# A change to a kernel

A Trainium2 kernel in raw Bass. Each change is traced through the code before it is run; then its result is given, and at the end why.

## The inputs

From the reference program:

~~~python
kernel_name = 'mk_xattn_ffn_d2_seqx_r2_1b20c8'
~~~

The reference program's inputs, by name, type and shape:

~~~text
x: float32 [8, 512, 512]
ctx_1024: float32 [8, 120, 512]
L0_xattn_Wq: float32 [512, 512]
L0_xattn_bq: float32 [512]
L0_xattn_Wk: float32 [512, 512]
L0_xattn_bk: float32 [512]
L0_xattn_Wv: float32 [512, 512]
L0_xattn_bv: float32 [512]
L0_ffn_rhs: float32 [512, 512]
L1_xattn_w_q: float32 [512, 512]
L1_xattn_w_k: float32 [512, 512]
L1_xattn_w_v: float32 [512, 512]
L1_xattn_w_o: float32 [512, 512]
L1_ffn_gate_w: float32 [9, 512]
L1_ffn_dyn_gate_w: float32 [8, 256, 512]
L1_ffn_dyn_up_w: float32 [8, 256, 512]
L1_ffn_dyn_down_w: float32 [8, 512, 256]
L1_ffn_sh_gate_w: float32 [1, 1024, 512]
L1_ffn_sh_up_w: float32 [1, 1024, 512]
L1_ffn_sh_down_w: float32 [1, 512, 1024]
~~~

## The kernel

This version passes the check below. Parts that the changes do not touch are left out, as marked.

~~~python
import concourse.bass as bass
from concourse import mybir
from contextlib import ExitStack
import math
f32 = mybir.dt.float32
f16 = mybir.dt.float16
bf16 = mybir.dt.bfloat16
u32 = mybir.dt.uint32
ALU = mybir.AluOpType
ACT = mybir.ActivationFunctionType
AX = mybir.AxisListType
P = 128
B, S, D = 8, 512, 512
J = 120
T = B * S
NT = T // P
# ... lines 17 to 19 left out
HEADS, DH = 16, 32
HC = P // DH
E = 8
IE, IS = 256, 1024
CAP = 640
# ... lines 25 to 27 left out
CT = CAP // P
# ... lines 29 to 36 left out
def need(eng, sem, n):
    if isinstance(n, int) and n <= 0:
        return
    if isinstance(sem, Again):
        sem, n = sem.handle, sem.reached + n
    eng.wait_ge(sem, n)
class Again:
    def __init__(self, handle, reached):
        self.handle, self.reached = handle, reached
# ... lines 46 to 52 left out
class Scope:
# ... lines 54 to 56 left out
    def sb(self, name, shape, dt=f32):
        return self.ctx.enter_context(self.nc.sbuf_tensor(self.stage + name, shape, dt))
    def ps(self, name, shape, dt=f32):
        return self.ctx.enter_context(self.nc.psum_tensor(self.stage + name, shape, dt))
    def sem(self, name):
        handle = self.nc.alloc_semaphore(self.stage + name)
        Scope.semaphores.append(handle)
        return handle
# ... lines 65 to 72 left out
        last = pe.matmul(out, lhs(a, k), rhs(b, k), start=n == 0, stop=n == len(terms) - 1)
# ... lines 74 to 91 left out
    def before(self, dve, u, read=None):
# ... lines 93 to 112 left out
def front(g, io, m, banks):
    LEAD, LAG = 8, 7
    NH = JB // 2
    KN, QS = HC * KC * J, HC * KC * P // 2
# ... lines 117 to 131 left out
    rsum = m.sb("rsum", [P, 4, 1])
    rinv = m.sb("rinv", [P, 4, 1])
    pT = g.late(8 * D + 2 * J, [P, 2, 2, P], f16)
    lst = m.sb("lst", [P, 4, 6])
# ... lines 136 to 140 left out
    scale = m.sb("scale", [P, 4, 1])
# ... lines 142 to 145 left out
    yq = g.late(7 * D, [P, D])
# ... lines 147 to 179 left out
    ctx_in, bias_in = [m.sem(f"ctx_in{n}") for n in range(2)], m.sem("bias_in")
# ... lines 181 to 185 left out
    b_hi, b_lo, b_prod, col_mm, col_ok, dot_ok, cb_hi, cb_lo = (
        m.sem(n) for n in ("b_hi", "b_lo", "b_prod", "col_mm", "col_ok", "dot_ok", "cb_hi", "cb_lo"))
    m_mm, m_hi, m_lo, b_mm, b_ok = (m.sem(n) for n in ("m_mm", "m_hi", "m_lo", "b_mm", "b_ok"))
    j_mm, j_f, j_hi, j_lo = (m.sem(n) for n in ("j_mm", "j_f", "j_hi", "j_lo"))
    id0, memsets, consts, rounds = m.sem("id0"), m.sem("memsets"), m.sem("consts"), m.sem("rounds")
    r_s1, r_s2, r_q, r_dg, r_mm, r_out, r_bc, r_b = (
        m.sem(n) for n in ("r_s1", "r_s2", "r_q", "r_dg", "r_mm", "r_out", "r_bc", "r_b"))
    k_out = m.sem("k_out")
    id16_ok = m.sem("id16_ok")
    zero_out = m.sem("zero_out")
# ... lines 196 to 209 left out
    def counted(kinds, n):
        return sum(kind in kinds for kind, _ in jobs[:n + 1])
# ... lines 212 to 231 left out
    def sync(sp):
        def half(n):
# ... lines 234 to 259 left out
        weight("L1_wqT")
        sp.wait_ge(memsets, 2)
        for n in range(CAP // P):
# ... lines 263 to 268 stand in the diff
            tiles(3 + n, slice(16 + 4 * n, 20 + 4 * n))
        for h in range(2):
            sp.wait_ge(j_hi, upto("k1", h))
            sp.wait_ge(j_lo, upto("k1", h))
            for b in range(TB * h, TB * h + TB):
                rows = io["k_rows"][b].rearrange("p q (k n) -> p (q k) n", k=KC)
                sp.dma_start(rows, g.k1[:, :, :, b * J:(b + 1) * J].rearrange("p q k n -> p (q k) n")).then_inc(k_out, 16)
        sp.wait_ge(k_out, 16 * B)
        packed_keys(sp, g, io, 0)
    def gpsimd(pool):
        pool.memset(g.ident[:, :], 0.0).then_inc(id0, 1)
        pool.memset(ones, 1.0).then_inc(memsets, 1)
        pool.memset(eps4[:, :], EPS).then_inc(consts, 1)
        pool.memset(half4[:, :], -0.5).then_inc(consts, 1)
        pool.memset(gain4[:, :], SC0 / WS).then_inc(consts, 1)
        pool.memset(g.half[:, :], -0.5).then_inc(consts, 1)
        pool.memset(g.eps[:, :], EPS).then_inc(consts, 1)
        pool.memset(g.one[:, :], 1.0).then_inc(consts, 1)
        pool.memset(g.ws[:, :], WS).then_inc(consts, 1)
        pool.wait_ge(id0, 1)
        pool.affine_select(out=g.ident[:, :], in_=g.ident[:, :], compare_op=ALU.not_equal, fill=1.0,
                           base=0, pattern=[[-1, P]], channel_multiplier=1).then_inc(id0, 1)
        pool.memset(yq[:, :], 0.0).then_inc(memsets, 1)
        pool.wait_ge(consts, 7)
# ... lines 293 to 301 left out
        def first_residual(u):
            if live(u):
                pool.wait_ge(a["y_ok"], u + 1)
                pool.tensor_tensor(g.x[:, u, :], g.x[:, u, :], y[:, u % 2], ALU.add).then_inc(a["x_new"], 1)
        def inverse_root(u):
            if live(u):
# ... lines 308 to 312 left out
                pool.tensor_tensor(lrstd[:, e], lve[:, e], g.half[:, 0:1], ALU.pow).then_inc(q["root"], 1)
        def row_scale(u):
            if live(u):
                e = u % 4
                pool.wait_ge(q["root"], u + 1)
                pool.wait_ge(q["scale"], u + 1)
                need(pool, q["y_ok"], u - 3)
                pool.tensor_tensor(ysc[:, e], scale[:, e], lrstd[:, e], ALU.mult).then_inc(q["ysc"], 1)
        def second_residual(u):
            if live(u):
                pool.wait_ge(q["y_ok"], u + 1)
                pool.tensor_tensor(g.x[:, u, :], g.x[:, u, :], yq[:, :], ALU.add).then_inc(q["x_new"], 1)
# ... lines 325 to 333 left out
    def scalar(act):
# ... lines 335 to 371 left out
        def job_high(n):
            kind, ix = jobs[n]
            rows, cols = shape(kind)
            hi = job_parts(kind, ix)[0]
# ... lines 376 to 461 left out
    def vector(dve):
# ... lines 463 to 493 left out
        def first_keys_low(mm):
            hi, lo = m0_parts(mm, 0)
# ... lines 496 to 535 left out
        def job_low(n):
            kind, ix = jobs[n]
            rows, cols = shape(kind)
            hi, lo = job_parts(kind, ix)
# ... lines 540 to 574 left out
        def maximum(u):
            if live(u):
                dve.wait_ge(a["sim"], u + 1)
                dve.tensor_reduce(nmax[:, u % 4], sim[:, u % 2], AX.X, ALU.max, negate=True).then_inc(a["max"], 1)
# ... lines 579 to 582 left out
        def inverse_sum(u):
            if live(u):
                dve.wait_ge(a["exp"], u + 1)
                need(dve, a["y_ok"], u - 3)
                dve.reciprocal(rinv[:, u % 4], rsum[:, u % 4]).then_inc(a["sum"], 1)
        def second_statistics(u):
            if live(u):
                dve.wait_ge(a["x_new"], u + 1)
                dve.bn_stats(lst[:, u % 4], g.x[:, u, :]).then_inc(q["stats"], 1)
        def second_aggregate(u):
            if live(u):
# ... lines 594 to 596 left out
                dve.bn_aggr(lmv[:, u % 4], lst[:, u % 4]).then_inc(q["aggr"], 1)
        def largest(u):
            if live(u):
                dve.wait_ge(q["xc"], u + 1)
                dve.tensor_reduce(amax[:, u % 4], xc[:, :], AX.X, ALU.max, apply_absolute_value=True).then_inc(q["amax"], 1)
        def row_scale(u):
            if live(u):
                dve.wait_ge(q["amax"], u + 1)
                need(dve, q["ysc"], u - 3)
                dve.tensor_scalar(scale[:, u % 4], amax[:, u % 4], 1e-12 * EPS ** 0.5, -1 / 127.0, ALU.max,
                                  ALU.mult).then_inc(q["scale"], 1)
        def inverse_scale(u):
            if live(u):
                dve.wait_ge(q["scale"], u + 1)
                need(dve, q["xr"], u - 3)
                dve.reciprocal(inv[:, u % 4], scale[:, u % 4]).then_inc(q["inv"], 1)
        def rescaled(u):
            if live(u):
# ... lines 615 to 621 stand in the diff
        def step(t):
            if -8 <= t < -4:
                first_keys_low(t + 8)
            if job_at(t - 1) is not None and jobs[job_at(t - 1)][0] == "v0":
# ... lines 626 to 672 left out
        dve.wait_ge(bias_in, 48)
        dve.tensor_copy(bsp[:, 0], bqk[:, :, :]).then_inc(b_hi, 1)
        dve.tensor_tensor(bprod[:, :], bqk[:, 0, :], bqk[:, 1, :], ALU.mult).then_inc(b_prod, 1)
        dve.wait_ge(b_hi, 1)
# ... lines 677 to 691 left out
    def tensor(pe):
        for half in range(2):
# ... lines 694 to 810 left out
        def outputs(u):
            if live(u):
                b = u // TB
                if u == 0:
                    pe.wait_ge(r_b, 1)
# ... lines 816 to 821 left out
        def integers_transposed(u):
            if live(u):
# ... lines 824 to 827 left out
                if u == 0:
                    pe.wait_ge(id16_ok, 1)
# ... lines 830 to 864 left out
                keys(ring[mm][:, 0:NH], mm, 0, 1).then_inc(m_mm, 1)
            yield from step(t)
        return step_first
# ... lines 868 to 874 stand in the diff
    done.a, done.q, done.j_mm, done.j_hi, done.j_lo, done.jobs = a, q, j_mm, j_hi, j_lo, counted(REAL, NJ - 1)
    return done
def tokens(eng, g, io, b, c, done):
    for i in range(TB):
        src = io["xt_tiles"][b * TB + i, :, :].rearrange("p (a n) -> p a n", n=P)
        eng.dma_start(g.xs[:, c, :, :, i * P:(i + 1) * P].rearrange("p q k n -> p (q k) n"), src).then_inc(done, 16)
def attention1(g, io, m, banks, f):
    LEAD, LAG = 6, 5
    PLACE = (1, 0, 2, 3)
    SM = 7 * D + KC * HC * J
# ... lines 885 to 891 left out
    rsum = g.early(SM + 2 * HEADS, [P, 2, HEADS])
# ... lines 893 to 916 left out
    def sync(sp):
        sp.wait_ge(f.j_mm, f.jobs)
        sp.dma_start(gwf[:, :, :], io["gwT"].rearrange("(k p) n -> p k n", p=P)).then_inc(gw_in, 16)
        def step(t):
            if live(t) and t % TB == 3:
                b = t // TB
                if b + 1 < B:
                    need(sp, c4["s_mm"], KC * TB * b)
                    if b == 0:
                        sp.wait_ge(f.a["exp"], NT)
                        sp.wait_ge(f.q["y_ok"], NT)
# ... lines 928 to 1001 left out
    def vector(dve):
# ... lines 1003 to 1073 left out
        def logits(u):
# ... lines 1075 to 1169 left out
    def tensor(pe):
# ... lines 1171 to 1246 left out
        def product(u, half):
            if not live(u):
                return
            if half == 0:
# ... lines 1251 to 1253 left out
                if u == 0:
                    pe.wait_ge(f.q["y_ok"], NT)
# ... lines 1256 to 1302 left out
    done = State()
    done.steps = range(-LEAD, NT + LAG)
    done.engines = sync, gpsimd, scalar, vector, tensor
    done.xs_in, done.w_lo, done.rows_out, done.gt_out = xs_in, w_lo, rows_out, gt_out
    done.q_mm, done.q_lo, done.xt_mm, done.y_mm, done.of, done.g_tr, done.g_lo, done.l_mm, done.l_ok = (
# ... lines 1308 to 1313 stand in the diff
BIG = 1e30
OFF = float(1 << 20)
class Route:
    def __init__(self, sem, g):
        word = [6 * D + IS // P * D]
        def sb(shape, dt=f32):
            tile = g.land(word[0], shape, dt)
            word[0] += math.prod(shape[1:]) // (2 if dt == bf16 else 1)
            return tile
        A = lambda name: sb([P, NT, E])
        V = lambda name: sb([P, NT, 1])
# ... lines 1325 to 1336 stand in the diff
        tri = sb([P, P], bf16)
# ... lines 1338 to 1376 stand in the diff
                act.activation(ex[:, :, :], diff[:, :, :], ACT.Exp, scale=-1 / WS).then_inc(exp_out.handle, 1)
            if unit == 2 * TOPK:
                for k in range(1, TOPK):
                    need(act, exp_in, TOPK + k)
                    act.activation(pk[k - 1][:, :, :], pk[k - 1][:, :, :], ACT.Exp, scale=1 / WS).then_inc(exp_out.handle, 1)
            if unit == 2 * TOPK + 5:
# ... lines 1383 to 1389 stand in the diff
        def counted_wait(pe):
            need(pe, counted, 1)
        def pieces(dve, bank):
            chained = [0]
            def link(ins):
                chained[0] += 1
                ins.then_inc(done.handle, 1)
                need(dve, done, chained[0])
# ... lines 1398 to 1404 stand in the diff
            link(ts(rev[:, :, :], erow[:, :, :], -1.0, float(E), ALU.mult, ALU.add))
            for k in range(TOPK):
                link(reduce(thr[k][:, :, :], sm[:, :, :], AX.X, ALU.max))
                link(tt(eq[:, :, :], sm[:, :, :], wide(thr[k]), ALU.is_equal))
                link(tt(pr[:, :, :], eq[:, :, :], rev[:, :, :], ALU.mult))
                link(reduce(mx[:, :, :], pr[:, :, :], AX.X, ALU.max))
# ... lines 1411 to 1416 left out
                ts(diff[:, :, :], fac[:, :, :], 0.0, None, ALU.max).then_inc(exp_in.handle, 1)
# ... lines 1418 to 1428 left out
            for k in range(1, TOPK):
                tt(pk[k - 1][:, :, :], thr[k][:, :, :], thr[0][:, :, :], ALU.subtract).then_inc(exp_in.handle, 1)
# ... lines 1431 to 1449 left out
            dve.tensor_copy(selb[:, :, :], sel[:, :, :]).then_inc(sel_ok.handle, 1)
# ... lines 1451 to 1454 left out
            dve.tensor_copy(counts[:, :, :, :], bank).then_inc(counted.handle, 1)
# ... lines 1456 to 1470 left out
            tt(full[:, :, :], full[:, :, :], mx[:, :, 0:1].to_broadcast([P, NT, E + 1]), ALU.subtract).then_inc(exp_in.handle, 1)
            yield
            need(dve, exp_out, 2 * TOPK)
            link(reduce(z[:, :, :], full[:, :, :], AX.X, ALU.add))
            link(reduce(sd[:, :, :], full[:, :, 0:E], AX.X, ALU.add))
            link(dve.reciprocal(z[:, :, :], z[:, :, :]))
            link(ts(z[:, :, :], z[:, :, :], 1 / (WS * HS), None, ALU.mult))
            link(tt(g.gsh[:, :, :], full[:, :, E:E + 1], z[:, :, :], ALU.mult))
            link(tt(sd[:, :, :], sd[:, :, :], z[:, :, :], ALU.mult))
# ... lines 1480 to 1499 stand in the diff
    sp.dma_start(to[:, 0:KC * IE].rearrange("p (k n) -> p k n", k=KC),
                 io["dyn_gT"][e, :, :].rearrange("(k p) n -> p k n", p=P)).then_inc(done.handle, 16)
    sp.dma_start(to[:, KC * IE:2 * KC * IE].rearrange("p (k n) -> p k n", k=KC),
                 io["dyn_uT"][e, :, :].rearrange("(k p) n -> p k n", p=P)).then_inc(done.handle, 16)
    sp.dma_start(to[:, 2 * KC * IE:WN].rearrange("p (k n) -> p k n", k=IE // P),
                 io["dyn_dT"][e, :, :].rearrange("(k p) n -> p k n", p=P)).then_inc(done.handle, 16)
def gather_rows(pool, g, io, e):
    for n in range(CT):
        pool.indirect_dma_start(
            out=g.ex_rows[:, e % 2, n, :], out_offset=None, in_=io["xn_rows"],
            in_offset=bass.IndirectOffsetOnAxis(ap=g.ex_slots[:, e * CT + n, 0:1], axis=0)).then_inc(g.ex_x_in[e % 2].handle, 16)
def shared(g, io, sem, banks, f, t):
    NC = IS // P
    HS2 = S // 2
    SEVEN = 3 * NC
# ... lines 1515 to 1526 left out
    c1, u2, u3, u4 = (g.old(30 * D + n * HS2, [P, HS2]) for n in range(4))
    tok = g.old(20 * D, [P, 2, 2, 4, 2, HS2], f16)
    t_raw, t_new = g.old(16 * D, [P, 2, S]), g.old(18 * D, [P, 4, HS2])
    ps_g, ps_u, ps_y = (banks[0], banks[2]), (banks[1], banks[3]), banks[4:8]
    part = [[b[:, n * HS2:(n + 1) * HS2] for b in banks[0:4]] for n in range(2)]
    s = {n: sem() for n in ("g_mm", "u_mm", "silu", "hf", "h_hi", "h_lo", "d_mm", "y_ok", "warm", "wd_hi", "wd_lo", "kept", "w0_hi", "w0_lo",
# ... lines 1533 to 1542 stand in the diff
        if b <= SEVEN // NC:
            need(eng, s["u_mm"], NC * b)
        else:
            need(eng, s["prod"], 7 * NC * b - 7 * SEVEN)
    def sync(sp):
        def step(b):
            if 0 <= b < B - 1:
# ... lines 1550 to 1555 stand in the diff
                    cs = slice(n * NC // 2, (n + 1) * NC // 2)
                    sp.dma_start(wd_raw[:, cs], down_rows[:, cs]).then_inc(wd_in[n].handle, 16)
                return
            if b >= 1:
                for i in range(TB):
                    need(sp, s["y_ok"], TB * (b - 1) + i + 1)
                    sp.dma_start(io["out"][bass.ds(((b - 1) * TB + i) * P, P), :], res[:, i]).then_inc(out_done.handle, 16)
            if b < B:
# ... lines 1564 to 1566 left out
                need(sp, out_done, 16 * TB * b)
                sp.dma_start(res[:, :, :], io["x_rows"][b * S:(b + 1) * S, :].rearrange("(i p) n -> p i n", p=P)) \
                    .then_inc(s["back"].handle, 16)
            if b == 0:
                for c in range(NC):
# ... lines 1572 to 1577 stand in the diff
        need(sp, t.xt_mm, NT)
        step(-1)
        yield
        for b in range(B + 1):
            step(b)
            yield "rows" if b == B - 1 else None
    def gpsimd(pool):
        need(pool, t.y_mm, NT)
        need(pool, t.o_mm, KC * NT)
        need(pool, t.l_mm, NT)
        need(pool, t.g_tr, NT)
# ... lines 1589 to 1598 stand in the diff
    def scalar(act):
        need(act, t.q_mm, NT)
        need(act, t.w_lo, B)
        act.activation(sg[:, 0, 0:1], g.half[:, 0:1], ACT.Silu).then_inc(s["warm"].handle, 1)
# ... lines 1603 to 1610 left out
        for v in range(SEVEN):
# ... lines 1612 to 1614 left out
            act.activation(sg[:, c % 2], ps_g[c % 2][:, :], ACT.Silu, scale=1 / WS).then_inc(s["silu"].handle, 1)
# ... lines 1616 to 1618 left out
            if v - 1 in SUMS_AT:
                n = SUMS_AT[v - 1]
                need(act, s["sums"], 5 * n + 4)
                act.activation(sums[:, 0, :, :, n * P:(n + 1) * P], s_new[:, :, :, :], ACT.Copy, scale=WS).then_inc(s["sums_hi"].handle, 1)
# ... lines 1623 to 1625 left out
            if b == 0:
# ... lines 1627 to 1629 left out
                act.activation(wd[:, 0, c], wd_raw[:, c], ACT.Copy, scale=WS).then_inc(s["wd_hi"].handle, 1)
            if b == 1 and c == 1:
                need(act, s["d_mm"], NC)
                need(act, s["wd_lo"], NC)
                for i in range(TB):
                    act.activation(kept[:, i], ps_y[i][:, :], ACT.Copy).then_inc(s["kept"].handle, 1)
            yield
        need(act, s["sums"], 5 * NC)
        for v in range(SEVEN, B * NC):
# ... lines 1639 to 1647 left out
            if b == B - 1 and c < 3:
                need(act, g.ex_w_in[0], 48)
                act.activation(g.ex_w0[:, 0, PARTS[c]], g.ex_raw[:, 0, PARTS[c]], ACT.Copy, scale=WS).then_inc(s["w0_hi"].handle, 1)
            need(act, s["mix"], 7 * w + 7)
            need(act, s["hf"], v - 1)
            act.activation(sg[:, c % 2], gate[:, :], ACT.Silu, scale=1 / WS).then_inc(s["silu"].handle, 1)
# ... lines 1654 to 1656 left out
    def vector(dve):
        pieces = routing.pieces(dve, bank)
        tt, stt = dve.tensor_tensor, dve.scalar_tensor_tensor
# ... lines 1660 to 1667 left out
        def token_sums(b):
            d = b % 2
            chained = [14 * (b - 3)]
            def link(ins):
                chained[0] += 1
                ins.then_inc(s["tok_new"].handle, 1)
                need(dve, s["tok_new"], chained[0])
# ... lines 1675 to 1694 left out
            def link(ins):
                nonlocal made
                made += 1
                ins.then_inc(s["sums"].handle, 1)
                need(dve, s["sums"], made)
# ... lines 1700 to 1718 left out
        for v in range(SEVEN):
# ... lines 1720 to 1724 left out
            stt(hf[:, c % 2], ps_u[c % 2][:, :], HS / WS, sg[:, c % 2], ALU.mult, ALU.mult).then_inc(s["hf"].handle, 1)
            yield
            low(v)
            if b == 0:
                need(dve, s["wd_hi"], c + 1)
                stt(wd[:, 1, c], wd_raw[:, c], WS, wd[:, 0, c], ALU.mult, ALU.subtract).then_inc(s["wd_lo"].handle, 1)
            if v == 2 * NC - 1:
                need(dve, s["kept"], TB)
                need(dve, s["back"], 16)
                for i in range(TB):
                    stt(res[:, i], kept[:, i], gsh[:, i, :], res[:, i], ALU.mult, ALU.add).then_inc(s["y_ok"].handle, 1)
# ... lines 1736 to 1750 left out
        for v in range(SEVEN, B * NC):
# ... lines 1752 to 1756 left out
            tt(u2[:, :], part[0][1], c1[:, :], ALU.add).then_inc(s["mix"].handle, 1)
            need(dve, s["prod"], 7 * w + 3)
            need(dve, s["mix"], 7 * w + 1)
            tt(u3[:, :], part[0][2], u2[:, :], ALU.add).then_inc(s["mix"].handle, 1)
# ... lines 1761 to 1763 left out
            tt(u4[:, :], part[0][3], u2[:, :], ALU.add).then_inc(s["mix"].handle, 1)
            need(dve, s["mix"], 7 * w + 2)
            need(dve, s["hf"], v)
            tt(up[:, HS2:S], part[0][3], u3[:, :], ALU.add).then_inc(s["mix"].handle, 1)
            ahead(b, c)
            if b == B - 1 and c < 3:
                need(dve, s["w0_hi"], c + 1)
                stt(g.ex_w0[:, 1, PARTS[c]], g.ex_raw[:, 0, PARTS[c]], WS, g.ex_w0[:, 0, PARTS[c]],
# ... lines 1772 to 1777 stand in the diff
            need(dve, s["prod"], 7 * w + 6)
            tt(up[:, 0:HS2], part[1][2], u3[:, :], ALU.add).then_inc(s["mix"].handle, 1)
            need(dve, s["prod"], 7 * w + 7)
            need(dve, s["mix"], 7 * w + 3)
            tt(gate[:, HS2:S], part[1][3], u4[:, :], ALU.add).then_inc(s["mix"].handle, 1)
# ... lines 1783 to 1787 left out
            stt(hf[:, c % 2], up[:, :], HS / WS, sg[:, c % 2], ALU.mult, ALU.mult).then_inc(s["hf"].handle, 1)
# ... lines 1789 to 1794 left out
    def tensor(pe):
# ... lines 1796 to 1819 left out
        for v in range(SEVEN):
# ... lines 1821 to 1835 left out
            if v == BORROW:
                routing.counted_wait(pe)
# ... lines 1838 to 1848 left out
        for v in range(SEVEN, B * NC):
# ... lines 1850 to 1861 left out
            else:
                need(pe, s["mix"], 7 * w - 2)
            product(part[0][0], lambda a, k: g.wgu[:, k, a, cs], lambda q, k: xT[:, d, q, k, left])
            if w == 0:
# ... lines 1866 to 1871 stand in the diff
            else:
                need(pe, s["mix"], 7 * w - 1)
            product(part[0][2], lambda a, k: sums[:, a, 2, k, cs], lambda q, k: tok[:, d, q, 2, k, :])
            if w == 0:
                need(pe, s["hf"], v)
# ... lines 1877 to 1882 stand in the diff
            need(pe, s["mix"], 7 * w + 2)
            product(part[1][2], lambda a, k: g.wgu[:, KC + 2 + k, a, cs], lambda q, k: tok[:, d, q, 3, k, :])
            need(pe, s["mix"], 7 * w + 4)
            product(part[1][3], lambda a, k: sums[:, a, 3, k, cs], lambda q, k: xT[:, d, q, 2 + k, right])
        for v in range(B * NC - 2, B * NC):
# ... lines 1888 to 1890 left out
    done = State()
    done.engines = sync, gpsimd, scalar, vector, tensor
    done.w0_hi, done.w0_lo, done.mix, done.y_ok = (s[n] for n in ("w0_hi", "w0_lo", "mix", "y_ok"))
    done.mixed = done.all_products = 7 * (B * NC - SEVEN)
    done.products = s["prod"]
    return done
def experts(g, io, sem, banks, f):
    TURNED = 2
    PARTED = slice(0, TURNED * P), slice(TURNED * P, CAP)
# ... lines 1900 to 1902 left out
    raw, xg, res, lst = g.ex_raw, g.ex_rows, g.ex_res, g.ex_slots
# ... lines 1904 to 1920 left out
    def slot(u, n):
# ... lines 1922 to 1926 left out
    def sync(sp):
        def rows_turned(u, c, n):
# ... lines 1929 to 1933 left out
            sp.dma_start_transpose(xT[:, c, :, :, n * P:(n + 1) * P].rearrange("p q k n -> p (q k) n"),
                                   halves[:, slot(u, n)].rearrange("p q n -> p (q n)")).then_inc(turned.handle, 16)
# ... lines 1936 to 1954 left out
    def gpsimd(pool):
        def step(e, d):
# ... lines 1957 to 1961 left out
            if ok(u):
                c = (d + 1) % 2
                need(pool, s["added"], 16 * CT * u)
                for n in range(CT):
                    need(pool, s["y_ok"], CT * u + n + 1)
                    pool.indirect_dma_start(
                        out=io["out"], out_offset=bass.IndirectOffsetOnAxis(ap=lst[:, u * CT + n, 0:1], axis=0),
                        in_=res[:, c, n, :], in_offset=None, compute_op=ALU.add).then_inc(s["added"].handle, 16)
# ... lines 1970 to 1976 left out
    def scalar(act):
        def silu(u, n):
# ... lines 1979 to 1982 left out
            act.activation(sg[:, n % 2, cols], ps_g[n % 2][:, cols], ACT.Silu, scale=1 / WS).then_inc(s["silu"].handle, 1)
# ... lines 1984 to 1989 left out
        def rows_high(u, c, n):
            if n >= TURNED:
                need(act, x_in[c], 16 * CT * (u // 2 + 1))
                slot_free(act, u, n)
                act.activation(halves[:, slot(u, n), 0], xg[:, c, n], ACT.Copy).then_inc(s["xt_hi"].handle, 1)
# ... lines 1995 to 1998 left out
            act.activation(xT[:, c, 0, :, n * P:(n + 1) * P], ps_x[n % 2][:, :, :], ACT.Copy).then_inc(s["xt_hi"].handle, 1)
        def output(u, c, i):
            need(act, s["y_mm"], CT * u + i + 1)
# ... lines 2002 to 2008 stand in the diff
                need(act, s["u_mm"], 4 * (u - 1))
            if n == 2:
                need(act, s["y_mm"], CT * (u - 1))
            act.activation(w[c][:, 0, PARTS[n]], raw[:, c, PARTS[n]], ACT.Copy, scale=WS).then_inc(s["w_hi"].handle, 1)
# ... lines 2013 to 2040 left out
    def vector(dve):
        def unit(u, d, n):
            v = 4 * u + n
            h, i = UNITS[n]
            cols, wide = PARTED[h], slice(0, width(h))
# ... lines 2046 to 2158 left out
def stages(nc, g, io):
    with ExitStack() as ctx:
        banks = [Scope(nc, ctx, "bank").ps(f"{n}", [P, D]) for n in range(8)]
        first = front(g, io, Scope(nc, ctx, "front"), banks)
        free = list(first.again)
        def sem():
            return Again(*free.pop())
# ... lines 2166 to 2176 stand in the diff
        def both(eng, n, join, after):
            begin = first.engines[n](eng)
            step, finish = second.engines[n](eng)
            behind = [(s, part) for s in second.steps for part in range(2)]
# ... lines 2181 to 2222 left out
def program(nc, io, out):
    Scope.semaphores = []
    with ExitStack() as ctx:
# ... lines 2226 to 2229 left out
        g.half = m.sb("half", [P, 1])
# ... lines 2231 to 2234 left out
        g.logits = m.sb("logits", [P, NT, E + 1])
# ... lines 2236 to 2239 left out
        half = g.wgu[:, 0:KC].rearrange("p k q n -> p (k q n)"), g.wgu[:, KC:2 * KC].rearrange("p k q n -> p (k q n)")
        g.m0 = half[0][:, 0:2 * KC * JB].rearrange("p (q k n) -> p q k n", q=2, k=KC)
        g.v0 = half[1][:, 0:2 * B * D].rearrange("p (q b n) -> p q b n", q=2, b=B)
        g.x_in = [m.sem(f"x_in{n}") for n in range(7)]
        g.keys_in = [m.sem(f"keys_in{n}") for n in range(2)]
        io = dict(io, out=out)
        io["xn_rows"] = nc.dram_tensor("xn_rows", [T + CAP, D], f32, kind="Internal").ap()
        io["x_rows"] = nc.dram_tensor("x_rows", [T, D], f32, kind="Internal").ap()
# ... lines 2248 to 2254 stand in the diff
            EARLY, LATE = KC * JB + KC * D, 9 * D
            land = a.sb("land", [P, 18 * D + KN + QN + EARLY + LATE])
            def view(region):
                def at(word, shape, dt=f32):
                    wide = dt in (f32, u32, mybir.dt.int32)
                    words = math.prod(shape[1:]) if wide else math.prod(shape[1:]) // 2
                    flat = region[:, word:word + words]
                    flat = flat if dt == f32 else flat.bitcast(dt)
# ... lines 2263 to 2280 left out
            g.queries = g.place[:, KN:KN + QN].bitcast(f16).rearrange("p (s r n) -> p s r n", s=2, r=HC)
            g.simb, g.rs = g.place[:, KN:KN + JB], g.place[:, 2 * D:3 * D]
            g.early, g.late = view(early), view(late)
            g.old = view(g.x[:, :, :].rearrange("p t n -> p (t n)"))
            g.ex_raw, g.ex_rows = g.land(6 * D, [P, 2, WN]), g.land(18 * D, [P, 2, CT, D])
# ... lines 2286 to 2291 stand in the diff
    import numpy as np
    c = np.ascontiguousarray
    def chunks(v):
        return c(v.reshape(KC, P).T)
# ... lines 2296 to 2315 left out
    io = {name: nc.dram_tensor("in_" + name, v.shape, mybir.dt.from_np(v.dtype), kind="ExternalInput").ap()
          for name, v in arrays.items()}
# ... lines 2318 to 2321 left out
~~~

## The check

Each version is built for the chip and then run in the instruction-level simulator with its race detector on. The run must end, and the outputs must be finite and agree with the reference within bounds. A version can fail by a data race, a semaphore race, a deadlock, NaN or inf, wrong values, a read of memory that it has not written, or a refusal by the build. The simulator fills memory that was never written with NaN and refuses most reads of bytes that still belong to an earlier tile.

## Change 1, to the kernel above

~~~diff
--- before.py
+++ after.py
@@ -263,6 +263,8 @@
             rows = slice(T + n * P, T + (n + 1) * P)
             sp.dma_start(io["xn_rows"][rows, :], yq).then_inc(zero_out, 16)
             sp.dma_start(io["out"][rows, :], yq).then_inc(zero_out, 16)
+        sp.dma_start(io["row_weights"][T * E:, :].rearrange("(p n) c -> p (n c)", p=P),
+                     yq[:, 0:CAP * E // P]).then_inc(zero_out, 16)
         for n, name in enumerate(("L1_wvT", "L1_wkT", "L1_wqT", "L1_woT")):
             sp.wait_ge(w_lo, splits_to(name))
             sp.wait_ge(w_hi, splits_to(name))
@@ -615,7 +617,7 @@
                 dve.wait_ge(q["y_mm"], u + 1)
                 dve.wait_ge(q["ysc"], u + 1)
                 if u == 0:
-                    dve.wait_ge(zero_out, 32 * (CAP // P))
+                    dve.wait_ge(zero_out, 32 * (CAP // P) + 16)
                 need(dve, q["x_new"], u)
                 dve.scalar_tensor_tensor(yq[:, :], ps_qy[:, :], ysc[:, u % 4], g.rs[:, :], ALU.mult,
                                          ALU.mult).then_inc(q["y_ok"], 1)
@@ -868,7 +870,8 @@
     done = State()
     done.steps = range(-LEAD, NT + LAG + 1)
     done.engines = sync, gpsimd, scalar, vector, tensor
-    done.again = [(x, 1) for x in (r_s2, r_bc, r_b, b_hi, b_lo, b_prod, col_mm, dot_ok, id16_ok)]
+    done.again = [(id0, 2), (consts, 7), (j_f, B), (bias_in, 48), (k_out, 16 * B), (zero_out, 16 * (2 * CT + 1))]
+    done.again += [(x, 1) for x in (r_s2, r_bc, r_b, b_hi, b_lo, b_prod, col_mm, dot_ok, id16_ok)]
     done.again += [(x, 2) for x in (r_s1, memsets, col_ok, row_sum, row_nb, b_mm, b_ok, ctx_hi, ctx_lo, rounds)]
     done.again += [(x, KC) for x in (r_q, r_dg, r_mm, r_out, cb_hi, cb_lo, row_c, wx_hi, wx_lo, g_mm, g_hi, g_lo, m_mm, m_hi, m_lo)]
     done.again += [(x, 16) for x in (*half_in, *loaded.values(), rhs_in, *ctx_in, *x_in)]
@@ -1308,6 +1311,14 @@
         s[n] for n in ("q_mm", "q_lo", "xt_mm", "y_mm", "of", "g_tr", "g_lo", "l_mm", "l_ok"))
     done.s_mm, done.exp, done.p_lo, done.o_mm = (c4[n] for n in ("s_mm", "exp", "p_lo", "o_mm"))
     return done
+LO = 32
+HI = CAP // LO
+EQ = P // LO
+WHOLE = 1.5 * 2.0 ** 23
+CONSTS = 9
+def high_of(m):
+    h, n = divmod(m, CT)
+    return n * (P // LO) + h
 TOPK = 4
 TOP_P = 0.75
 JITTER2 = 0.2
@@ -1325,12 +1336,12 @@
         sm, alive, absl, rev, eq, pr, diff, fac, ex, keep = (
             A(n) for n in ("sm", "alive", "absl", "rev", "eq", "pr", "diff", "fac", "ex", "keep"))
         oh = [A(f"oh{k}") for k in range(TOPK)]
-        rw, sel, pos, kept, wgt, slot = (A(n) for n in ("rw", "sel", "pos", "kept", "wgt", "slot"))
+        rw, sel, pos, kept, wgt = (A(n) for n in ("rw", "sel", "pos", "kept", "wgt"))
         cum0, cum1 = sm, absl
         thr = [V(f"thr{k}") for k in range(TOPK)]
         mult = [V(f"mult{k}") for k in range(TOPK)]
-        mx, athr, z, z8, csum, valid, rsum, sd, sk = (
-            V(n) for n in ("mx", "athr", "z", "z8", "csum", "valid", "rsum", "sd", "sk"))
+        mx, athr, z, z8, csum, valid, rsum, sd = (
+            V(n) for n in ("mx", "athr", "z", "z8", "csum", "valid", "rsum", "sd"))
         pk = [V(f"pk{k}") for k in range(1, TOPK)]
         full = sb([P, NT, E + 1])
         selb = sb([P, NT, E], bf16)
@@ -1338,39 +1349,83 @@
         one = sb([P, P], bf16)
         erow = sb([P, NT, E], mybir.dt.int32)
         token = sb([P, NT, 1], mybir.dt.int32)
-        blank = g.ex_slots.bitcast(mybir.dt.int32)
-        load = sb([P, NT, TOPK, 2], u32)
-        index = sb([P, NT, TOPK], u32)
+        empty = sb([P, 2, EQ, HI], mybir.dt.int32)
+        weight_at = sb([P, 2, EQ, HI], mybir.dt.int32)
+        name = sb([P, NT, 1])
+        PAIR = 2 * EQ * HI
+        absent, place, named, found = (g.land(6 * D + n * PAIR, [P, 2, EQ, HI]) for n in range(4))
+        entry = g.land(6 * D + 4 * PAIR, [P, 2 * EQ, HI, 2], u32).rearrange("p (a k) m c -> p a k m c", a=2)
+        hi, hi1, lo1 = oh[0], oh[1], oh[2]
+        row_of = g.land(6 * D, [P, NT, E * HI], f16)
+        col_of = g.land(11 * D, [P, NT, E * LO], f16)
         counts = g.land(g.ends - WN, [P, 2, NT, E])
         done = sem()
-        consts, exp_in, exp_out, sel_ok, count_mm, counted, lists = (
-            sem() for n in range(7))
-        blank_out, listed = g.soft[0], g.soft[1]
+        consts, exp_in, exp_out, sel_ok, count_mm, counted, placed, rowed, marked, list_mm, entries, weights_out, moved = (
+            sem() for n in range(13))
+        fetched = g.soft
         wide = lambda v: v[:, :, 0:1].to_broadcast([P, NT, E])
-        def constants(pool, io):
+        def constants(pool):
             pool.iota(erow[:, :, :], pattern=[[0, NT], [1, E]], base=0, channel_multiplier=0).then_inc(consts.handle, 1)
-            pool.iota(token[:, :, :], pattern=[[P, NT], [0, 1]], base=0, channel_multiplier=1).then_inc(consts.handle, 1)
-            pool.iota(blank[:, :, 0:1].rearrange("p (e n) c -> p e n c", e=E),
-                      pattern=[[0, E], [P, CAP // P], [0, 1]], base=T, channel_multiplier=1).then_inc(consts.handle, 1)
-            pool.memset(blank[:, :, 1:2], 0).then_inc(consts.handle, 1)
+            for half in range(2):
+                pool.iota(token[:, half * NT // 2:(half + 1) * NT // 2, :], pattern=[[P, NT // 2], [0, 1]],
+                          base=1 if half else -T // 2, channel_multiplier=1).then_inc(consts.handle, 1)
+                pool.iota(empty[:, half], pattern=[[-LO, EQ], [LO, HI // CT], [P, CT]],
+                          base=T - T // 2, channel_multiplier=1).then_inc(consts.handle, 1)
+                pool.iota(weight_at[:, half], pattern=[[1, EQ], [0, HI]], base=half * EQ + E * T // 2,
+                          channel_multiplier=0).then_inc(consts.handle, 1)
             pool.memset(one[:, :], 1.0).then_inc(consts.handle, 1)
-            need(pool, consts, 5)
+            need(pool, consts, CONSTS - 1)
             pool.affine_select(out=tri[:, :], in_=one[:, :], compare_op=ALU.is_ge, fill=0.0, base=0,
                                pattern=[[1, P]], channel_multiplier=-1).then_inc(consts.handle, 1)
-            need(pool, consts, 6)
-            pool.dma_start(io["lists"].rearrange("(n p) c -> p n c", p=P), blank[:, :, :].bitcast(u32)).then_inc(blank_out.handle, 16)
-            need(pool, blank_out, 16)
-        def scatter(pool, io):
-            need(pool, lists, 1)
-            for n in range(NT * TOPK):
-                t, k = divmod(n, TOPK)
-                need(pool, listed[n % 2], 16 * (n // 2))
+            need(pool, consts, CONSTS)
+        def marks(pool):
+            need(pool, placed, 1)
+            for j in range(LO):
+                pool.tensor_scalar(col_of.rearrange("p t (e j) -> p t e j", j=LO)[:, :, :, j], lo1[:, :, :], float(j + 1), None,
+                                   ALU.is_equal).then_inc(marked.handle, 1)
+        def list_products(pe, out):
+            need(pe, marked, LO)
+            need(pe, rowed, HI)
+            for half in range(2):
+                for t in range(NT):
+                    last = pe.matmul(out[:, half], col_of[:, t, half * EQ * LO:(half + 1) * EQ * LO],
+                                     row_of[:, t, half * EQ * HI:(half + 1) * EQ * HI], start=t == 0, stop=t == NT - 1)
+            last.then_inc(list_mm.handle, 1)
+        def list_entries(dve, out):
+            chained = [0]
+            def link(ins):
+                chained[0] += 1
+                ins.then_inc(entries.handle, 1)
+                need(dve, entries, chained[0])
+            flat = lambda v: v[:, :, :, :].rearrange("p a k m -> p a (k m)")
+            need(dve, list_mm, 1)
+            link(dve.tensor_copy(flat(found), out))
+            link(dve.tensor_scalar(absent[:, :, :, :], found[:, :, :, :], 0.0, None, ALU.is_equal))
+            link(dve.tensor_copy(named[:, :, :, :], empty[:, :, :, :]))
+            link(dve.scalar_tensor_tensor(place[:, :, :, :], found[:, :, :, :], 0.0, found[:, :, :, :], ALU.is_gt, ALU.subtract))
+            link(dve.tensor_tensor(absent[:, :, :, :], absent[:, :, :, :], named[:, :, :, :], ALU.mult))
+            link(dve.tensor_copy(named[:, :, :, :], weight_at[:, :, :, :]))
+            link(dve.tensor_tensor(place[:, :, :, :], absent[:, :, :, :], place[:, :, :, :], ALU.subtract))
+            link(dve.tensor_scalar(entry[:, :, :, :, 0], place[:, :, :, :], float(T // 2), None, ALU.add))
+            link(dve.scalar_tensor_tensor(entry[:, :, :, :, 1], place[:, :, :, :], float(E), named[:, :, :, :], ALU.mult, ALU.add))
+        def move(sp, io):
+            need(sp, placed, 1)
+            sp.dma_start(io["row_weights"][0:T * E, :].rearrange("(t p e) c -> p t (e c)", p=P, e=E), wgt[:, :, :]) \
+                .then_inc(weights_out.handle, 16)
+            need(sp, entries, 9)
+            to = g.ex_slots.rearrange("p (a e n) c -> p a e (n c)", a=2, e=EQ)
+            for h in range(HI // CT):
+                for k in range(EQ):
+                    sp.dma_start(to[h * LO:(h + 1) * LO, :, k, :],
+                                 entry[k * LO:(k + 1) * LO, :, k, h * CT:(h + 1) * CT, :].rearrange("p a n c -> p a (n c)")) \
+                        .then_inc(moved.handle, 16)
+        def fetch_weights(pool, io):
+            need(pool, moved, self.moves)
+            need(pool, weights_out, 16)
+            for n in range(E * CT):
                 pool.indirect_dma_start(
-                    out=io["lists"], out_offset=bass.IndirectOffsetOnAxis(ap=index[:, t, k:k + 1], axis=0),
-                    in_=load[:, t, k, :], in_offset=None, bounds_check=E * CAP - 1, oob_is_err=False) \
-                    .then_inc(listed[n % 2].handle, 16)
-            for turn in listed:
-                need(pool, turn, 16 * NT * TOPK // 2)
+                    out=g.ex_weights[:, n:n + 1], out_offset=None, in_=io["row_weights"],
+                    in_offset=bass.IndirectOffsetOnAxis(ap=g.ex_slots[:, n, 1:2], axis=0)).then_inc(fetched.handle, 16)
         def exponentials(act, unit):
             if unit % 2 == 1 and unit < 2 * TOPK:
                 need(act, exp_in, unit // 2 + 1)
@@ -1383,7 +1438,7 @@
                 need(act, exp_in, 2 * TOPK)
                 act.activation(full[:, :, :], full[:, :, :], ACT.Exp, scale=1 / WS).then_inc(exp_out.handle, 1)
         def count(pe, bank):
-            need(pe, consts, 6)
+            need(pe, consts, CONSTS)
             need(pe, sel_ok, 1)
             pe.matmul(bank[:, 0], tri[:, :], selb[:, :, :], start=True, stop=True)
             pe.matmul(bank[:, 1], one[:, :], selb[:, :, :], start=True, stop=True).then_inc(count_mm.handle, 1)
@@ -1398,7 +1453,8 @@
             lg = g.logits[:, :, 0:E]
             tt, ts, stt = dve.tensor_tensor, dve.tensor_scalar, dve.scalar_tensor_tensor
             reduce = dve.tensor_reduce
-            need(dve, consts, 6)
+            need(dve, consts, CONSTS)
+            link(dve.tensor_copy(name[:, :, :], token[:, :, :]))
             link(dve.memset(alive[:, :, :], 1.0))
             link(dve.tensor_copy(sm[:, :, :], lg))
             link(stt(absl[:, :, :], lg, -1.0, lg, ALU.mult, ALU.max))
@@ -1480,20 +1536,22 @@
             link(tt(wgt[:, :, :], rw[:, :, :], wide(sd), ALU.mult))
             link(tt(wgt[:, :, :], wgt[:, :, :], kept[:, :, :], ALU.mult))
             yield
-            link(stt(slot[:, :, :], erow[:, :, :], float(CAP), pos[:, :, :], ALU.mult, ALU.add))
-            link(ts(slot[:, :, :], slot[:, :, :], -1.0 - OFF, None, ALU.add))
-            link(tt(slot[:, :, :], slot[:, :, :], kept[:, :, :], ALU.mult))
-            for k in range(TOPK):
-                yield
-                link(tt(eq[:, :, :], oh[k][:, :, :], slot[:, :, :], ALU.mult))
-                link(reduce(sk[:, :, :], eq[:, :, :], AX.X, ALU.add))
-                link(ts(index[:, :, k:k + 1], sk[:, :, :], OFF, None, ALU.add))
-                link(tt(eq[:, :, :], oh[k][:, :, :], wgt[:, :, :], ALU.mult))
-                link(reduce(load[:, :, k, 1:2].bitcast(f32), eq[:, :, :], AX.X, ALU.add))
-                link(dve.tensor_copy(load[:, :, k, 0:1], token[:, :, :]))
-            dve.tensor_copy(sk[:, :, :], sk[:, :, :]).then_inc(lists.handle, 1)
-            yield
-        self.constants, self.scatter, self.exponentials = constants, scatter, exponentials
+            link(ts(hi[:, :, :], pos[:, :, :], 1.0 / LO, -(LO + 1) / (2.0 * LO), ALU.mult, ALU.add))
+            link(ts(hi[:, :, :], hi[:, :, :], WHOLE, None, ALU.add))
+            link(ts(hi[:, :, :], hi[:, :, :], WHOLE, None, ALU.subtract))
+            link(stt(lo1[:, :, :], hi[:, :, :], -float(LO), pos[:, :, :], ALU.mult, ALU.add))
+            stt(hi1[:, :, :], hi[:, :, :], 1.0, kept[:, :, :], ALU.add, ALU.mult).then_inc(placed.handle, 1)
+            yield
+            need(dve, placed, 1)
+            for m in range(HI):
+                stt(row_of.rearrange("p t (e m) -> p t e m", m=HI)[:, :, :, m], hi1[:, :, :], float(high_of(m) + 1),
+                    wide(name), ALU.is_equal, ALU.mult).then_inc(rowed.handle, 1)
+                if m % CT == CT - 1:
+                    yield
+        assert word[0] <= 28 * D, word[0]
+        self.constants, self.marks, self.exponentials = constants, marks, exponentials
+        self.entries, self.moved, self.moves = entries, moved, 16 * EQ * HI // CT
+        self.list_products, self.list_entries, self.move, self.fetch_weights = list_products, list_entries, move, fetch_weights
         self.count, self.counted_wait, self.pieces = count, counted_wait, pieces
 def expert_weights(sp, g, io, e, c):
     to, done = g.ex_raw[:, c], g.ex_w_in[c]
@@ -1533,10 +1591,12 @@
                             "prod", "c1", "mix", "tok_new", "tok_hi", "sums", "sums_hi", "raw_in", "back")}
     wd_in = [sem() for n in range(2)]
     x_in = [sem() for n in range(2)]
-    out_done, slots_in = g.out_done, g.soft[2]
+    out_done = g.out_done
     routing = Route(sem, g)
     SHIFT = 1
     BORROW = NC + 4 + SHIFT
+    LISTS_AT = SEVEN + 2
+    list_bank = banks[1][:, HS2:HS2 + 2 * EQ * HI].rearrange("p (a n) -> p a n", a=2)
     bank = ps_u[SHIFT % 2][:, :].rearrange("p (a t e) -> p a t e", a=2, e=E)
     kept = wd_raw[:, 0:TB]
     def products_done(eng, b):
@@ -1550,6 +1610,8 @@
                 c = (b + 1) % 2
                 products_done(sp, b)
                 tokens(sp, g, io, b + 1, c, x_in[c].handle)
+            if b == LISTS_AT // NC + 2:
+                routing.move(sp, io)
             if b == -1:
                 down_rows = io["sh_dT"].rearrange("(c p) n -> p c n", p=P)
                 for n in range(2):
@@ -1572,6 +1634,7 @@
                     sp.dma_start(s_raw[c], io["sh_guT"][:, c * P:(c + 1) * P].rearrange("(k p) n -> p k n", p=P)) \
                         .then_inc(s["raw_in"].handle, 16)
             if b == B - 2:
+                need(sp, routing.moved, routing.moves)
                 for e in range(2):
                     expert_weights(sp, g, io, e, e)
         need(sp, t.s_mm, KC * NT)
@@ -1589,10 +1652,9 @@
         for n in range(2):
             need(pool, t.rows_out[n], 8 * NT)
             need(pool, t.gt_out[n], 8 * NT)
-        routing.constants(pool, io)
-        routing.scatter(pool, io)
-        pool.dma_start(g.ex_slots[:, :, :], io["lists"].rearrange("(n p) c -> p n c", p=P)).then_inc(slots_in.handle, 16)
-        need(pool, slots_in, 16)
+        routing.constants(pool)
+        routing.marks(pool)
+        routing.fetch_weights(pool, io)
         for e in range(2):
             gather_rows(pool, g, io, e)
         yield
@@ -1772,6 +1834,8 @@
                     ALU.mult, ALU.subtract).then_inc(s["w0_lo"].handle, 1)
             if c == 1:
                 rows(b - 1, range(2))
+            if v == LISTS_AT:
+                routing.list_entries(dve, list_bank)
             need(dve, s["prod"], 7 * w + 5)
             need(dve, s["silu"], v)
             tt(gate[:, 0:HS2], part[1][0], c1[:, :], ALU.add).then_inc(s["mix"].handle, 1)
@@ -1866,6 +1930,8 @@
                 need(pe, s["hf"], v - 1)
             else:
                 need(pe, s["mix"], 7 * w - 6)
+            if v == LISTS_AT + 1:
+                need(pe, routing.entries, 1)
             product(part[0][1], lambda a, k: sums[:, a, 1, k, cs], lambda q, k: tok[:, d, q, 1, k, :])
             if w == 0:
                 need(pe, s["silu"], v)
@@ -1877,6 +1943,9 @@
             else:
                 need(pe, s["mix"], 7 * w)
             product(part[0][3], lambda a, k: sums[:, a, 0, k, cs], lambda q, k: tok[:, d, q, 0, k, :])
+            if v == LISTS_AT:
+                need(pe, s["mix"], 7 * w + 1)
+                routing.list_products(pe, list_bank)
             down(v - 2)
             need(pe, s["c1"], w + 1)
             product(part[1][0], lambda a, k: g.wgu[:, 2 + k, a, cs], lambda q, k: xT[:, d, q, 2 + k, left])
@@ -2002,7 +2071,7 @@
             if i == 0:
                 need(act, s["added"], 16 * CT * (u - 1))
             act.activation(res[:, c, i], ps_y[i % 2][:, :], ACT.Copy,
-                           scale=lst[:, u * CT + i, 1:2].bitcast(f32)).then_inc(s["y_ok"].handle, 1)
+                           scale=g.ex_weights[:, u * CT + i:u * CT + i + 1]).then_inc(s["y_ok"].handle, 1)
         def weights_high(u, c, n):
             need(act, w_in[c], 48 * (u // 2 + 1))
             if n == 0:
@@ -2166,11 +2235,11 @@
         g.x_out = sem()
         second = attention1(g, io, Scope(nc, ctx, "attention1"), banks, first)
         spare = Scope(nc, ctx, "moe")
-        chain = spare.sem("lists_and_added")
+        chain = spare.sem("weights_and_added")
         turns = [spare.sem(f"turn{n}") for n in range(2)]
-        g.soft = Again(chain, 0), [Again(turn, 0) for turn in turns], Again(chain, 16)
-        g.ex_x_in = [Again(turn, 16 * NT * TOPK // 2) for turn in turns]
-        g.ex_added = Again(chain, 16 + 16)
+        g.soft = Again(chain, 0)
+        g.ex_x_in = [Again(turn, 0) for turn in turns]
+        g.ex_added = Again(chain, 16 * E * CT)
         g.out_done, g.ex_w_in = sem(), [sem() for n in range(2)]
         third = shared(g, io, sem, banks, first, second)
         fourth = experts(g, io, sem, banks, third)
@@ -2248,7 +2317,7 @@
         io["xt_tiles"] = nc.dram_tensor("xt_tiles", [NT, P, 2 * KC * P], f16, kind="Internal").ap()
         io["q_rows"] = nc.dram_tensor("q_rows", [NT, P, 2, KC * P], f16, kind="Internal").ap()
         io["k_rows"] = nc.dram_tensor("k_rows", [B, P, 2, KC * J], f16, kind="Internal").ap()
-        io["lists"] = nc.dram_tensor("lists", [E * CAP, 2], u32, kind="Internal").ap()
+        io["row_weights"] = nc.dram_tensor("row_weights", [(T + CAP) * E, 1], f32, kind="Internal").ap()
         with ExitStack() as actx:
             a = Scope(nc, actx, "att")
             KN, QN = HC * KC * J, HC * KC * P
@@ -2286,6 +2355,7 @@
             g.ex_res = g.old(21 * D, [P, 2, CT, D])
             g.ex_w0 = g.land(ends - WN, [P, 2, WN], f16)
             g.ex_slots = g.land(ends - WN - E * CT * 2, [P, E * CT, 2], u32)
+            g.ex_weights = g.logits.rearrange("p t e -> p (t e)")[:, 0:E * CT]
             g.gsh = g.land(ends - WN - E * CT * 2 - NT, [P, NT, 1])
             stages(nc, g, io)
 def layout(a):
~~~

### Trace

1. Hunks in order.
- Front `sync`: adds a zero DMA from `yq` into the `row_weights` tail, and the `zero_out` wait grows by 16.
- `done.again`: six more reusable semaphores.
- New constants `LO`=32, `HI`=20, `EQ`=4, `CONSTS`=9 and `high_of`.
- `Route`: drops `slot`, `sk`, `blank`, `load`, `index`. Adds `empty`, `weight_at`, `name`, `absent/place/named/found/entry`, `row_of`, `col_of` and 13 semaphores instead of 7.
- Scatter is replaced by `marks`, `list_products`, `list_entries`, `move`, `fetch_weights`.
- `pieces`: its tail computes `hi`, `lo1`, `hi1` and `row_of`.
- `shared`: `list_bank` in bank 1, and calls at v=26, v=27, b=5 and b=6.
- `experts`: the ACT scale is read from `g.ex_weights`.
- `stages`: `g.soft` and `ex_added` share `chain`, and the turns start at 0.
- `program`: DRAM `row_weights`, and `ex_weights` as a view of `g.logits`.

2. Zero tail. It holds 640*8 = 5120 words, and `yq[:, 0:40]` gives 128*40 = 5120. `memsets` at 2 precedes the DMA. DVE's first overwrite of `yq` waits 32*5+16 = 176 = 11*16. The counts agree.

3. Semaphore stock. `id0` gets 2 increments, `consts` 7 memsets, `k_out` 8*16 and `zero_out` 16*(10+1). `j_f` and `bias_in` have their increments in lines left out, though the wait on `bias_in` is 48. Six more are supplied and 13-7 = 6 more taken, so the stock balances. The additions sit at the front, so `free.pop()` reaches them last.

4. Constants. `erow` makes 1, the loop 2*3 = 6, `one` reaches 8 = `CONSTS - 1`, and `tri` reaches 9. The `empty` iota has counts 4, 4, 5 = 80, matching `[EQ, HI]` = 80 contiguous words.

5. Space. `word[0]` starts at 14D. The 19 A tiles take 4864 words, the 19 V tiles 608, `full` 288, `selb` 128, `tri` and `one` 128, `erow` 256, `token` 32, `empty` and `weight_at` 320, `name` 32. The sum is 6656 = 13D, ending at 27D, below the assert at 28D.

6. Does `col_of` (11D to 19D) destroy live tiles? It covers the first ten A tiles, `sm` through `keep`; `oh[0]` begins at 19D. Pool writes it after `placed`, and DVE's later work reads none of those ten; its `row_of` instructions read `hi1` and `name`. `row_of` takes 32*160/2 = 2560 words, 6D to 11D. The shared `kept` view of `wd_raw` is read by DVE at v=15. The new tail has the same five yields after its first as the old one, and unit 13 already handles the exponentials, so `row_of` falls after that read by the printed unit numbering. The exact pairing of pieces with v is left out.

7. Arithmetic. `pos` is 1-based. With pos-1 = 32h+l, `hi` before rounding is h + l/32 - 31/64, within 0.484 of h, and `WHOLE` rounds it. The extremes l=0 and l=31 both give h. `lo1` is l+1, matched against j+1. `hi1` is 0 for an entry not kept. Names run -2048..-1 and 1..2048, exact in fp16. Positive `found` yields found-1, negative yields found; adding 2048 restores the token. Empty slots yield T+slot. The largest weight index is 4735*8+7 = 37887, inside 37888 rows. `high_of(19)` = 4*4+3 = 19 and `high_of(5)` = 1, which fit the move's h*LO and n*P placement.

8. Bank 1. `list_bank` is columns 256..415. Only seven products exist, and `part[1][1]` is not among them. At v=26, w=2, PE waits `mix` 15, the read of `part[0][1]`. Half 1's `start` clears the bits of a finished half 0, which leaves its data alone, as the Trainium skill's PSUM page states. DVE copies the bank after `list_mm`; PE's next bank 1 write at v=27 waits `entries` 1. No collision follows there.

9. Does v=26 lock up? PE waits `marked` 32 and `rowed` 20. Pool needs only `placed`, and DVE emits `row_of` in earlier pieces. DVE makes `mix` 15 before it waits `list_mm`. SP moves at b=26//8+2 = 5 after 9 entries. No cycle appears in the printed lines.

10. Move and reuse. The scratch tiles total 960 words from 6D, over `row_of`, written after `list_mm`. Sixteen DMAs give 256, equal to `moves`. Expert weights at b=6 wait `moved`. `fetch_weights` waits `moved` and `weights_out` before the gathers land on `ex_rows` (18D to 28D), which cover `wgt`. `logits` has been read by then, since `moved` follows DVE's entries. These orders hold.

11. Who orders the writes of `ex_weights` before ACT reads them? Pool issues 40 indirect DMAs, each `.then_inc(fetched.handle, 16)` on `chain`, reaching 640. After them stand `gather_rows` for e=0 and 1 and a `yield`; no wait on `fetched` is printed. The old block ended in `need(pool, slots_in, 16)`, which covered the weights inside `ex_slots`. That wait is gone.

12. Does `ex_added = Again(chain, 640)` cover it? ACT's output has `need(act, s["added"], 16 * CT * (u - 1))`. At u=0 n is -80, at u=1 it is 0, and `need` returns at `n <= 0` before adding `reached`. Pool's own `need(pool, s["added"], 16 * CT * u)` is also empty at u=0. At u=2 ACT waits for 720, which does include all fetches. So u=0 and u=1 read `g.ex_weights` columns 0..9 with no wait on `chain`.

13. Could `x_in` supply the order? ACT's `y_mm` wait leads back to the row gathers on `turns`, issued by Pool after the fetches on the same queue. The Trainium skill's "DMA: Bandwidth & Descriptors" says two DMAs through the same engine are not ordered in their writes and that the completion semaphore is the ordering available. It also says the semaphore write is strongly ordered behind earlier writes of that SDMA engine, across its queues. With 128 partitions on all 16 engines, a full later count would thus physically imply the earlier writes. Whether the detector credits that is not stated; by semaphore edges alone the pair is unordered. Some expert lines are left out, but no changed line there names `fetched`.

14. Weighing. Arithmetic, sizes, bank use and the main chain close. What stays open is the DMA write of `ex_weights` against ACT's scale read at u=0 and u=1. In time the fetch finishes long before, so wrong values are unlikely; a data race report is the expected failure, and a pass remains possible if queue order is credited.

Verdict before the run: it fails with a data race (chance of passing: 42 in 100).

### Result

The version passed the check.

## Why change 1 passed

A near version failed with a data race:

~~~text
PsumBankConflict: PSUM bank conflict (core 0): DVE READ(bank_1) and the earlier PE WRITE(bank_1) both use PSUM bank 1, partitions 0-31, and nothing orders them: the earlier instruction is PE instruction #7573 and engine DVE is only synchronized with PE instructions through #7551.
Prior Instruction I-20502 :  PE Matmult out=[dt.float32@bank_1_set+256:[[512, 128], [1, 80]]] in=[dt.float16@att_land_set+7584:[[47360, 128], [1, 80]], dt.float16@att_land_set+13568:[[47360, 128], [1, 128]]] start_tensor_calc=False stop_tensor_calc=False tile_size=(128, 128) tile_position=(0, 0) 
[cut]
~~~

From that version to this one:

~~~diff
--- before.py
+++ after.py
@@ -1370,5 +1370,5 @@
                 pool.iota(token[:, half * NT // 2:(half + 1) * NT // 2, :], pattern=[[P, NT // 2], [0, 1]],
                           base=1 if half else -T // 2, channel_multiplier=1).then_inc(consts.handle, 1)
-                pool.iota(empty[:, half], pattern=[[-LO, EQ], [P, HI // CT], [LO * HI // CT, CT]],
+                pool.iota(empty[:, half], pattern=[[-LO, EQ], [LO, HI // CT], [P, CT]],
                           base=T - T // 2, channel_multiplier=1).then_inc(consts.handle, 1)
                 pool.iota(weight_at[:, half], pattern=[[1, EQ], [0, HI]], base=half * EQ + E * T // 2,
@@ -1551,5 +1551,5 @@
         assert word[0] <= 28 * D, word[0]
         self.constants, self.marks, self.exponentials = constants, marks, exponentials
-        self.moved, self.moves = moved, 16 * EQ * HI // CT
+        self.entries, self.moved, self.moves = entries, moved, 16 * EQ * HI // CT
         self.list_products, self.list_entries, self.move, self.fetch_weights = list_products, list_entries, move, fetch_weights
         self.count, self.counted_wait, self.pieces = count, counted_wait, pieces
@@ -1931,4 +1931,6 @@
             else:
                 need(pe, s["mix"], 7 * w - 6)
+            if v == LISTS_AT + 1:
+                need(pe, routing.entries, 1)
             product(part[0][1], lambda a, k: sums[:, a, 1, k, cs], lambda q, k: tok[:, d, q, 1, k, :])
             if w == 0:
@@ -1943,4 +1945,5 @@
             product(part[0][3], lambda a, k: sums[:, a, 0, k, cs], lambda q, k: tok[:, d, q, 0, k, :])
             if v == LISTS_AT:
+                need(pe, s["mix"], 7 * w + 1)
                 routing.list_products(pe, list_bank)
             down(v - 2)
~~~

The tight place is PSUM bank 1. `list_bank` takes columns 256 to 415, and at v=26 (w=2) `tt(u2[:, :], part[0][1], c1[:, :], ALU.add)` reads columns 0 to 255 of the same bank. Disjoint columns give no safety: the Trainium skill's PSUM page makes the unit a bank within a 32-partition quadrant, and the message names bank 1, partitions 0-31.

This version puts `need(pe, s["mix"], 7 * w + 1)` ahead of `routing.list_products(pe, list_bank)`. At w=2 that is 15, the increment on the `u2` read, so PE's list matmuls start only after it. Nothing later in that trip reads bank 1 until `list_entries`, which waits on `list_mm`.

The near version lacks this wait. Its message names a PE write at `bank_1_set+256` with 80 columns, a list matmul, against a DVE read of bank 1 synchronised only through #7551 when the write is #7573. The DVE operand is not printed. `list_entries` waits on `list_mm`, which follows every list matmul, so its read would be synchronised past #7573; the `u2` read is the printed DVE read of bank 1 in that trip that remains. The other two changed places do not make this fault: the `empty` iota changes values only, and `need(pe, routing.entries, 1)` orders PE's next write at columns 0 to 255 behind a DVE read. The page reports that such a collision raises an error on trn2. This kernel on a chip: not run.

The unawaited `fetched` count raised no report. The first row gathers follow the weight fetches on Pool's queue. The DMA page says SWDGE posts from all 16 engines and that each increment lands after that engine's earlier writes. Which edge the checker credits is not shown.

The trace in hindsight. Step 14's ranking went wrong. What step 11 observes is true: `need(pool, slots_in, 16)` is gone and no wait on `fetched` is printed. Step 13 found the cover, the later full count on `turns`, and cited the strongly ordered semaphore write, but then called the pair unordered by semaphore edges alone. Step 14 ranked the race first on that ground, and the run reported none.

The printed code shows most of the chain, with some expert lines left out: `routing.fetch_weights(pool, io)` comes before `gather_rows(pool, g, io, e)` on the same queue, and ACT's scale read sits behind `need(act, s["y_mm"], CT * u + i + 1)`, whose operands come from those gathers. Step 13's quoted page rule, that DMA writes on one queue are unordered, concerns a dependent DMA issued without a semaphore wait; here the reader is behind the later DMA's full count.

Step 12's counts hold: no wait at u=0 and u=1, 720 at u=2. Step 8 rightly closed the near version's fault with `mix` 15.

To carry over. When a matmul group is placed in spare columns of a PSUM bank, check every other engine's access to the whole bank and find the increment that ends it. When a DMA's own count is not awaited, check whether a later DMA on the same queue, awaited in full, runs on all its engines before calling a race.
